# A change to a kernel

A Trainium2 kernel in Tile. Each change is traced through the code before it is run; then its result is given, and at the end why.

## The inputs

From the reference program:

~~~python
kernel_name = 'mk_decoder_preln_d2_seqx_r4_845cf4'
~~~

The reference program's inputs, by name, type and shape:

~~~text
x: float32 [8, 112, 512]
ctx_512: float32 [8, 375, 128]
L0_attn_Wq: float32 [512, 2048]
L0_attn_bq: float32 [2048]
L0_attn_Wk: float32 [512, 512]
L0_attn_bk: float32 [512]
L0_attn_Wv: float32 [512, 512]
L0_attn_bv: float32 [512]
L0_attn_Wo: float32 [2048, 512]
L0_attn_bo: float32 [512]
L0_attn_sinks: float32 [32]
L0_xattn_Wq: float32 [2048, 512]
L0_xattn_w_kc_q: float32 [16, 128, 384]
L0_xattn_w_kc_kv: float32 [16, 128, 128]
L0_xattn_W_qr: float32 [16, 384, 64]
L0_xattn_W_kr: float32 [16, 128, 64]
L0_xattn_Wo: float32 [512, 2048]
L0_ffn_w_fc: float32 [2048, 512]
L0_ffn_w_proj: float32 [512, 2048]
L1_attn_Wq: float32 [2048, 512]
L1_attn_Wk: float32 [512, 512]
L1_attn_Wv: float32 [512, 512]
L1_attn_Wo: float32 [512, 2048]
L1_xattn_Wq: float32 [512, 512]
L1_xattn_Wkv_expand: float32 [1024, 128]
L1_xattn_Wout: float32 [512, 512]
L1_ffn_Wg: float32 [2, 512, 8]
L1_ffn_bg: float32 [2, 8]
L1_ffn_Wup: float32 [6, 512, 256]
L1_ffn_bup: float32 [6, 256]
L1_ffn_Wsw: float32 [6, 256, 256]
L1_ffn_bsw: float32 [6, 256]
L1_ffn_Wdn: float32 [6, 256, 512]
L1_ffn_bdn: float32 [6, 512]
L1_ffn_Wsu: float32 [512, 512]
L1_ffn_bsu: float32 [512]
L1_ffn_Wsa: float32 [256, 256]
L1_ffn_bsa: float32 [256]
L1_ffn_Wsd: float32 [512, 512]
L1_ffn_bsd: float32 [512]
~~~

## The kernel

This version passes the check below.

~~~python
from contextlib import ExitStack
import numpy as np
import concourse.bass as bass
import concourse.tile as tile
from concourse import mybir
from concourse._compat import with_exitstack
F32 = mybir.dt.float32
AF = mybir.ActivationFunctionType
ALU = mybir.AluOpType
AX = mybir.AxisListType
P = 128
NB, T, D = 8, 112, 512
NC = D // P
HB = NB // 2
HT = HB * T
L, LC, NLC = 375, 125, 3
DCTX = 128
NEG = -1.0e30
G = 4
_CONSTS = {}
def _constants():
    f = np.float32
    def rope(layer, e, width):
        sign = np.where(np.arange(P) % width < width // 2, f(-1.0), f(1.0))[:, None]
        cos, sin, scale = np.cos(e).astype(f), np.sin(e).astype(f) * sign, f(width**-0.5)
        return {
            f"cosk{layer}": cos, f"sink{layer}": sin, f"cosq{layer}": cos * scale, f"sinq{layer}": sin * scale,
        }
    def freqs(n, dim):
        inv = (f(1.0) / f(10000.0) ** (np.arange(0, dim, 2, dtype=f) / f(dim))).astype(f)
        return np.arange(n, dtype=f)[:, None] * inv[None, :]
    def tall(a):
        out = np.zeros((P, a.shape[1]), f)
        out[: a.shape[0]] = a
        return out
    f0 = freqs(T, 64)
    e0 = np.concatenate([f0, f0], 1)
    e0 = np.concatenate([e0, e0], 1).T
    e1 = np.repeat(freqs(T, 128), 2, axis=1).T
    ek = np.repeat(freqs(L, DCTX), 2, axis=1)
    ck, sk = np.cos(ek).astype(f), np.sin(ek).astype(f)
    sk[:, : DCTX // 2] *= f(-1.0)
    def rows(a):
        return a.reshape(NLC, LC, DCTX).transpose(1, 0, 2).reshape(LC, NLC * DCTX)
    i, j = np.arange(T)[:, None], np.arange(T)[None, :]
    m0 = np.where((j > i) | (i - j >= 64), f(NEG), f(0.0)).astype(f)
    m1 = np.where(j > i, f(NEG), f(0.0)).astype(f)
    before = np.tile((np.arange(8)[None, :] < np.arange(8)[:, None]).astype(f).reshape(1, 64), (P, 1))
    parts = {
        "ident": np.eye(P, dtype=f),
        **rope(0, e0, 64),
        **rope(1, e1, 128),
        "mask0": tall(m0),
        "mask1": tall(m1),
        "before": before,
        "coskv": tall(rows(ck)),
        "sinkv": tall(rows(sk)),
        "ones": np.ones((P, P), f),
    }
    at, out = 0, []
    for name, a in parts.items():
        _CONSTS[name] = (at, a.shape[1])
        at += a.shape[1]
        out.append(a)
    return np.ascontiguousarray(np.concatenate(out, 1))
_COLS = {"bq": 16, "bk": 4, "bup": 12, "bsw": 12, "bsu": 4, "bsa": 2}
_ROWS = {"bv": 512, "bo": 512, "sinks": 32, "bg": 16}
def _spans(widths):
    at, out = 0, {}
    for k, n in widths.items():
        out[k] = (at, n)
        at += n
    return out, at
def _tiles(w):
    n = w.shape[0] // D
    return w.reshape(n, NC, P, D).transpose(0, 2, 1, 3).reshape(n, P, NC * D)
def _column_tiles(w):
    n = w.shape[1] // D
    return w.reshape(NC, P, n, D).transpose(2, 1, 0, 3).reshape(n, P, NC * D)
def _layout(a):
    out = {"x": a["x"], "ctx": a["ctx_512"], "consts": _constants()}
    wq = a["L0_attn_Wq"].reshape(D, 4, 2, 4, 64).transpose(0, 1, 3, 2, 4).reshape(D, 2048)
    bq = a["L0_attn_bq"].reshape(4, 2, 4, 64).transpose(0, 2, 1, 3).reshape(16, P)
    wo = a["L0_attn_Wo"].reshape(4, 2, 4, 64, D).transpose(0, 2, 1, 3, 4).reshape(2048, D)
    out["a_q"], out["a_o"] = _column_tiles(wq), _tiles(wo)
    out["a_kv"] = np.concatenate([_tiles(a["L0_attn_Wk"]), _tiles(a["L0_attn_Wv"])], 0)
    out["b_q"] = a["L0_xattn_Wq"].reshape(4, 4, P, D).transpose(0, 2, 1, 3).reshape(4, P, 4 * D)
    out["b_o"] = a["L0_xattn_Wo"].T.reshape(4, 4, P, D).transpose(0, 2, 1, 3).reshape(4, P, 4 * D)
    kcq = a["L0_xattn_w_kc_q"].reshape(4, 4, P, 3, P).transpose(0, 4, 1, 3, 2)
    out["b_kcq"] = kcq.reshape(4, P, 4 * 3 * P)
    qr = a["L0_xattn_W_qr"].reshape(4, 4, 3, P, 64).transpose(0, 3, 1, 2, 4)
    out["b_qr"] = qr.reshape(4, P, 4 * 3 * 64)
    kr = a["L0_xattn_W_kr"].reshape(4, 4, P, 64).transpose(0, 3, 1, 2)
    out["b_kr"] = kr.reshape(4, 64, 4 * P)
    kckv = a["L0_xattn_w_kc_kv"].reshape(4, 4, P, P).transpose(0, 2, 1, 3)
    out["b_kckv"] = kckv.reshape(4, P, 4 * P)
    out["c_w"] = np.concatenate([_column_tiles(a["L0_ffn_w_fc"].T), _tiles(a["L0_ffn_w_proj"].T)], 0)
    out["d_q"], out["d_o"] = _column_tiles(a["L1_attn_Wq"].T), _tiles(a["L1_attn_Wo"].T)
    out["d_kv"] = np.concatenate([_tiles(a["L1_attn_Wk"].T), _tiles(a["L1_attn_Wv"].T)], 0)
    out["e_qo"] = np.concatenate([_tiles(a["L1_xattn_Wq"].T), _tiles(a["L1_xattn_Wout"].T)], 0)
    out["e_kv"] = a["L1_xattn_Wkv_expand"].T
    up = a["L1_ffn_Wup"].reshape(3, 2, D, 256).transpose(0, 2, 1, 3).reshape(3, D, D)
    up = np.concatenate([up, a["L1_ffn_Wsu"][None]], 0)
    out["f_up"] = up.reshape(4, NC, P, D).transpose(0, 2, 1, 3).reshape(4, P, NC * D)
    dn = np.concatenate([a["L1_ffn_Wdn"].reshape(1536, D), a["L1_ffn_Wsd"]], 0)
    out["f_dn"] = _tiles(dn)
    sw = np.concatenate([a["L1_ffn_Wsw"], a["L1_ffn_Wsa"][None]], 0)
    out["f_sw"] = sw.reshape(7, 2, P, 256).transpose(2, 0, 1, 3).reshape(P, 14 * 256)
    out["f_g"] = a["L1_ffn_Wg"].reshape(2, NC, P, 8).transpose(2, 0, 1, 3).reshape(P, 64)
    out["f_bd"] = np.concatenate([a["L1_ffn_bdn"], a["L1_ffn_bsd"][None]], 0)
    cols = [bq, a["L0_attn_bk"], a["L1_ffn_bup"], a["L1_ffn_bsw"], a["L1_ffn_bsu"], a["L1_ffn_bsa"]]
    out["cols"] = np.concatenate([c.reshape(-1, P) for c in cols], 0).T
    rows = [a["L0_attn_bv"], a["L0_attn_bo"], a["L0_attn_sinks"], a["L1_ffn_bg"]]
    out["rows"] = np.concatenate([r.reshape(1, -1) for r in rows], 1)
    return {k: np.ascontiguousarray(v) for k, v in out.items()}
@with_exitstack
def decoder(ctx: ExitStack, tc: tile.TileContext, i: dict, out: bass.AP):
    nc = tc.nc
    cpool = ctx.enter_context(tc.tile_pool(name="cpool", bufs=1))
    wpool = ctx.enter_context(tc.tile_pool(name="wpool", bufs=8))
    xpool = ctx.enter_context(tc.tile_pool(name="xpool", bufs=2))
    spool = ctx.enter_context(tc.tile_pool(name="spool", bufs=4))
    x = cpool.tile([T, NB, D], F32, name="x")
    for b in range(NB):
        nc.sync.dma_start(out=x[:, b, :], in_=i["x"][b])
    consts = cpool.tile([P, i["consts"].shape[1]], F32, name="consts")
    nc.scalar.dma_start(out=consts, in_=i["consts"])
    def const(name, parts=P):
        at, n = _CONSTS[name]
        return consts[:parts, at : at + n]
    ident = const("ident")
    spans, n = _spans(_COLS)
    cols = cpool.tile([P, n], F32, name="cols")
    nc.scalar.dma_start(out=cols, in_=i["cols"])
    def col(name, k):
        return cols[:, spans[name][0] + k : spans[name][0] + k + 1]
    rspans, n = _spans(_ROWS)
    rows = cpool.tile([T, n], F32, name="rows")
    nc.scalar.dma_start(out=rows, in_=i["rows"].partition_broadcast(T))
    def row(name):
        return rows[:, rspans[name][0] : rspans[name][0] + rspans[name][1]]
    eps5 = cpool.tile([P, 1], F32, name="eps5")
    nc.vector.memset(eps5, 1e-5)
    eps6 = cpool.tile([P, 1], F32, name="eps6")
    nc.vector.memset(eps6, 1e-6)
    ctxT = cpool.tile([P, NB, T], F32, name="ctxT")
    def weight(src, name):
        t = wpool.tile([P, 4, D], F32, tag="w", name=name)
        nc.sync.dma_start(out=t.rearrange("p a b -> p (a b)"), in_=src)
        return t
    def mm(psum, name):
        return psum.tile([P, D], F32, tag="mm", name=name)
    def accumulate(ps, pairs):
        for k, (lhsT, rhs) in enumerate(pairs):
            nc.tensor.matmul(ps, lhsT, rhs, start=(k == 0), stop=(k == len(pairs) - 1))
    def bcols(b):
        return slice((b % HB) * T, (b % HB + 1) * T)
    def norm_scale(mv, eps, n, name):
        rstd = spool.tile([T, n], F32, tag="rstd", name=f"rstd_{name}")
        nc.scalar.activation(rstd, mv[:, :, 1], AF.Sqrt, bias=eps[:T])
        nc.vector.reciprocal(rstd, rstd)
        return rstd
    def layernorm(srcs, dsts, eps, name):
        n = len(srcs)
        mv = spool.tile([T, n, 2], F32, tag="mv", name=f"mv_{name}")
        for k, s in enumerate(srcs):
            st = spool.tile([T, 6], F32, tag="st", name=f"st_{name}_{k}")
            nc.vector.bn_stats(st, s)
            nc.vector.bn_aggr(mv[:, k, :], st)
        rstd = norm_scale(mv, eps, n, name)
        for k, (s, d) in enumerate(zip(srcs, dsts)):
            nc.vector.tensor_scalar(d, s, mv[:, k, 0:1], rstd[:, k : k + 1], ALU.subtract, ALU.mult)
    def transposed(psum, src, dst, name, tag="t"):
        pt = psum.tile([P, D], F32, tag=tag, name=f"pt_{name}")
        for c in range(NC):
            nc.tensor.transpose(pt[:, c * T : (c + 1) * T], src[:, c * P : (c + 1) * P], ident[:T, :T])
        nc.scalar.copy(dst, pt[:, :HT].rearrange("p (c t) -> p c t", c=NC))
    def normed_halves(pool, psum, name, tag="t"):
        halves = []
        for hf in range(2):
            xT = xpool.tile([P, NC, HT], F32, tag="xT", name=f"xT_{name}_{hf}")
            bs = range(hf * HB, (hf + 1) * HB)
            xn = [pool.tile([T, D], F32, tag="xn", name=f"xn_{name}_{b}") for b in bs]
            layernorm([x[:, b, :] for b in bs], xn, eps5, f"{name}_{hf}")
            for k, b in enumerate(bs):
                transposed(psum, xn[k], xT[:, :, bcols(b)], f"{name}_{b}", tag)
            halves.append(xT)
        return halves
    def softmax(pool, heads, n, scale, mask, sink, name):
        p = pool.tile([T, 4, n], F32, tag="p", name=f"p_{name}")
        nmax = spool.tile([T, 4], F32, tag="nmax", name=f"nmax_{name}")
        total = spool.tile([T, 4], F32, tag="total", name=f"total_{name}")
        if len(heads) == 1:
            ps = heads[0]
            if mask is not None:
                nc.vector.scalar_tensor_tensor(
                    p, ps, scale, mask.unsqueeze(1).to_broadcast([T, 4, n]), ALU.mult, ALU.add
                )
                src, scale = p, 1.0
            else:
                src = ps
            if sink is None:
                nc.vector.tensor_reduce(nmax, src, AX.X, ALU.max, negate=True)
            else:
                nc.vector.tensor_reduce(nmax, src, AX.X, ALU.max)
                nc.vector.tensor_tensor(nmax, nmax, sink, ALU.max)
                nc.vector.tensor_scalar(nmax, nmax, -1.0, None, ALU.mult)
            if scale != 1.0:
                nc.vector.tensor_scalar(nmax, nmax, scale, None, ALU.mult)
            for h in range(4):
                nc.scalar.activation(
                    p[:, h, :], src[:, h, :], AF.Exp, bias=nmax[:, h : h + 1], scale=scale,
                    accum_out=total[:, h : h + 1],
                )
        else:
            for h in range(4):
                ps = heads[h]()
                nc.vector.tensor_reduce(nmax[:, h : h + 1], ps, AX.X, ALU.max, negate=True)
                nc.scalar.activation(
                    p[:, h, :], ps, AF.Exp, bias=nmax[:, h : h + 1], scale=1.0, accum_out=total[:, h : h + 1]
                )
        if sink is not None:
            es = spool.tile([T, 4], F32, tag="es", name=f"es_{name}")
            nc.vector.tensor_tensor(es, sink, nmax, ALU.add)
            nc.scalar.activation(es, es, AF.Exp)
            nc.vector.tensor_tensor(total, total, es, ALU.add)
        nc.vector.reciprocal(total, total)
        nc.gpsimd.tensor_tensor(p, p, total.unsqueeze(2).to_broadcast([T, 4, n]), ALU.mult)
        return p
    def probs_transposed(pool, psum, p, name):
        pt = psum.tile([P, D], F32, tag="t", name=f"ppt_{name}")
        for h in range(4):
            nc.tensor.transpose(pt[:T, h * T : (h + 1) * T], p[:, h, :], ident[:T, :T])
        pT = pool.tile([T, 4 * T], F32, tag="pT", name=f"pT_{name}")
        nc.vector.tensor_copy(pT, pt[:T, : 4 * T])
        return pT
    def project_out(psum, b, pairs, name):
        ps = mm(psum, f"po_{name}_{b}")
        accumulate(ps[:T, :], pairs)
        nc.vector.tensor_tensor(x[:, b, :], x[:, b, :], ps[:T, :], ALU.add)
    def self_attention(layer, psum):
        l0 = layer == 0
        key = "ad"[layer]
        width = 64 if l0 else 128
        half = width // 2
        with tc.tile_pool(name=f"at{layer}", bufs=2, reuse_waits="tile") as pool:
            wk = weight(i[f"{key}_kv"][0], f"wk{layer}")
            wv = weight(i[f"{key}_kv"][1], f"wv{layer}")
            xT = normed_halves(pool, psum, f"at{layer}", "mm")
            v = pool.tile([T, NB, D], F32, tag="v", bufs=1, name=f"v{layer}")
            for b in range(NB):
                ps = mm(psum, f"pv{layer}_{b}")
                accumulate(ps[:T, :], [(xT[b // HB][:, c, bcols(b)], wv[:, c, :]) for c in range(NC)])
                if l0:
                    nc.vector.tensor_tensor(v[:, b, :], ps[:T, :], row("bv"), ALU.add)
                    nc.gpsimd.tensor_tensor(x[:, b, :], x[:, b, :], row("bo"), ALU.add)
                else:
                    nc.vector.tensor_copy(v[:, b, :], ps[:T, :])
            def roped(dst, w, at, xh, bias, which, name):
                cos, sin = (
                    const(f"{n}{which}{layer}").unsqueeze(1).to_broadcast([P, HB, T]) for n in ("cos", "sin")
                )
                ps = mm(psum, f"pr_{name}")
                accumulate(ps[:, :HT], [(w[:, c, at : at + P], xh[:, c, :]) for c in range(NC)])
                raw = pool.tile([P, HT], F32, tag="raw", bufs=3, name=f"raw_{name}")
                if bias is None:
                    nc.scalar.copy(raw, ps[:, :HT])
                else:
                    nc.scalar.activation(raw, ps[:, :HT], AF.Identity, bias=bias)
                turned = pool.tile([P, HT], F32, tag="turned", bufs=3, name=f"turned_{name}")
                for at in range(0, P, half):
                    other = at ^ half
                    nc.sync.dma_start(out=turned[at : at + half, :], in_=raw[other : other + half, :])
                by_batch = lambda t: t.rearrange("p (b t) -> p b t", b=HB)
                nc.gpsimd.tensor_tensor(by_batch(dst), by_batch(raw), cos, ALU.mult)
                nc.vector.tensor_tensor(by_batch(turned), by_batch(turned), sin, ALU.mult)
                nc.gpsimd.tensor_tensor(dst, dst, turned, ALU.add)
            def attend(g, units, qT, kT, oT, nm):
                ps = psum.tile([P, 8, P], F32, tag="s", bufs=1, name=f"ps_{nm}")
                for h in range(4):
                    for u, (b, s) in enumerate(units):
                        at = slice(s * width, (s + 1) * width)
                        nc.tensor.matmul(
                            ps[:T, 4 * u + h, :T], qT[at, h, bcols(b)], kT[at, bcols(b)], start=True, stop=True
                        )
                n = T + 1 if l0 else T
                p = pool.tile([T, 8, n], F32, tag="p", name=f"p_{nm}")
                src = ps[:T, :, :T]
                if l0:
                    nc.gpsimd.tensor_copy(p[:, :, T], row("sinks")[:, 8 * g : 8 * g + 8])
                    nc.vector.tensor_tensor(
                        p[:, :, :T], src, const("mask0", T).unsqueeze(1).to_broadcast([T, 8, T]), ALU.add
                    )
                    src = p
                nmax = spool.tile([T, 8], F32, tag="nmax", name=f"nmax_{nm}")
                nc.vector.tensor_reduce(nmax, src, AX.X, ALU.max, negate=True)
                total = spool.tile([T, 8], F32, tag="total", name=f"total_{nm}")
                for h in range(8):
                    nc.scalar.activation(
                        p[:, h, :], src[:, h, :], AF.Exp, bias=nmax[:, h : h + 1], accum_out=total[:, h : h + 1]
                    )
                nc.vector.reciprocal(total, total)
                nc.gpsimd.tensor_tensor(
                    p[:, :, :T], p[:, :, :T], total.unsqueeze(2).to_broadcast([T, 8, T]), ALU.mult
                )
                pt = psum.tile([P, 8, P], F32, tag="t", bufs=1, name=f"ppt_{nm}")
                for h in range(8):
                    nc.tensor.transpose(pt[:T, h, :T], p[:, h, :T], ident[:T, :T])
                pT = pool.tile([T, 8, T], F32, tag="pT", name=f"pT_{nm}")
                nc.vector.tensor_copy(pT, pt[:T, :, :T])
                banks = 1 if l0 else 2
                po = psum.tile([P, banks, D], F32, tag="o", bufs=2 // banks, name=f"po_{nm}")
                for u, (b, s) in enumerate(units):
                    at, kv = slice(s * width, (s + 1) * width), g * (P // width) + s
                    nc.tensor.matmul(
                        po[at, 0 if l0 else u, :HT], v[:, b, kv * width : (kv + 1) * width],
                        pT[:, 4 * u : 4 * u + 4, :].rearrange("p h q -> p (h q)"), start=True, stop=True,
                    )
                for u, b in enumerate(sorted({b for b, _ in units})):
                    nc.scalar.copy(oT[:, :, bcols(b)], po[:, u, :HT].rearrange("p (h q) -> p h q", h=4))
            for g in range(G):
                wq = weight(i[f"{key}_q"][g], f"wq{layer}_{g}")
                wo = weight(i[f"{key}_o"][g], f"wo{layer}_{g}")
                if g % 2 == 0:
                    wos, oTs = [], []
                wos.append(wo)
                for hf in range(2):
                    nm = f"{layer}_{g}_{hf}"
                    kT = pool.tile([P, HT], F32, tag="kT", name=f"kT_{nm}")
                    roped(kT, wk, g * P, xT[hf], col("bk", g) if l0 else None, "k", f"k_{nm}")
                    qT = pool.tile([P, 4, HT], F32, tag="qT", name=f"qT_{nm}")
                    for c in range(4):
                        roped(qT[:, c, :], wq, c * P, xT[hf], col("bq", 4 * g + c) if l0 else None, "q", f"q_{nm}_{c}")
                    if g % 2 == 0:
                        oTs.append(pool.tile([P, 8, HT], F32, tag="oT", name=f"oT_{nm}"))
                    oT = oTs[hf]
                    bs = list(range(hf * HB, (hf + 1) * HB))
                    units = [[(b, 0), (b, 1)] for b in bs] if l0 else [[(b, 0), (b + 1, 0)] for b in bs[::2]]
                    for k, unit in enumerate(units):
                        attend(g, unit, qT, kT, oT[:, 4 * (g % 2) : 4 * (g % 2) + 4, :], f"{nm}_{k}")
                    if g % 2:
                        for b in bs:
                            project_out(
                                psum, b, [(oT[:, c, bcols(b)], wos[c // 4][:, c % 4, :]) for c in range(8)], nm
                            )
    def folded_weights(pool, psum, g):
        wq = weight(i["b_q"][g], f"bq_{g}")
        woT = weight(i["b_o"][g], f"bo_{g}")
        kcq = pool.tile([P, 4, 3, P], F32, tag="kcq", bufs=1, name=f"kcq_{g}")
        nc.sync.dma_start(out=kcq.rearrange("p a b c -> p (a b c)"), in_=i["b_kcq"][g])
        qr = pool.tile([P, 4, 3, 64], F32, tag="qr", bufs=1, name=f"qr_{g}")
        nc.sync.dma_start(out=qr.rearrange("p a b c -> p (a b c)"), in_=i["b_qr"][g])
        kr = pool.tile([64, 4, P], F32, tag="kr", bufs=1, name=f"kr_{g}")
        nc.sync.dma_start(out=kr.rearrange("p a b -> p (a b)"), in_=i["b_kr"][g])
        kckv = pool.tile([P, 4, P], F32, tag="kckv", bufs=1, name=f"kckv_{g}")
        nc.sync.dma_start(out=kckv.rearrange("p a b -> p (a b)"), in_=i["b_kckv"][g])
        ps = mm(psum, f"pB_{g}")
        for h in range(4):
            accumulate(ps[:64, h * P : (h + 1) * P], [(qr[:, h, c, :], kcq[:, h, c, :]) for c in range(3)])
        rk = pool.tile([64, 4, P], F32, tag="rk", bufs=1, name=f"rk_{g}")
        nc.vector.tensor_copy(rk.rearrange("p a b -> p (a b)"), ps[:64, :])
        ps = mm(psum, f"pA_{g}")
        for h in range(4):
            nc.tensor.matmul(ps[:, h * P : (h + 1) * P], rk[:, h, :], kr[:, h, :], start=True, stop=True)
        kd = pool.tile([P, 4, P], F32, tag="kd", bufs=1, name=f"kd_{g}")
        nc.vector.tensor_copy(kd.rearrange("p a b -> p (a b)"), ps)
        m = wpool.tile([P, NC, D], F32, tag="w", name=f"m_{g}")
        for c in range(NC):
            ps = mm(psum, f"pM_{g}_{c}")
            for h in range(4):
                nc.tensor.matmul(
                    ps[:, h * P : (h + 1) * P], wq[:, h, c * P : (c + 1) * P], kd[:, h, :], start=True, stop=True
                )
            nc.scalar.copy(m[:, c, :], ps)
        vo = wpool.tile([P, 4, D], F32, tag="w", name=f"vo_{g}")
        for h in range(4):
            ps = mm(psum, f"pV_{g}_{h}")
            nc.tensor.matmul(ps, kckv[:, h, :], woT[:, h, :], start=True, stop=True)
            nc.vector.tensor_copy(vo[:, h, :], ps)
        return m, vo
    def load_context(pool, psum, kv, kvT):
        cosk = const("coskv", LC).rearrange("p (c d) -> p c d", c=NLC)
        sink = const("sinkv", LC).rearrange("p (c d) -> p c d", c=NLC)
        hd = DCTX // 2
        for b in range(NB):
            raw = pool.tile([LC, NLC, DCTX], F32, tag="raw", bufs=2, name=f"ctx_{b}")
            nc.sync.dma_start(out=raw, in_=i["ctx"][b].rearrange("(c p) d -> p c d", p=LC))
            by = pool.tile([LC, NLC, DCTX], F32, tag="by", bufs=1, name=f"ctxr_{b}")
            nc.gpsimd.tensor_tensor(by[:, :, :hd], raw[:, :, hd:], sink[:, :, :hd], ALU.mult)
            nc.gpsimd.tensor_tensor(by[:, :, hd:], raw[:, :, :hd], sink[:, :, hd:], ALU.mult)
            nc.vector.tensor_tensor(kv[:, b], raw, cosk, ALU.mult)
            nc.vector.tensor_tensor(kv[:, b], kv[:, b], by, ALU.add)
            pt = psum.tile([P, D], F32, tag="t", name=f"pkv_{b}")
            for c in range(NLC):
                nc.tensor.transpose(pt[:, c * LC : (c + 1) * LC], kv[:, b, c, :], ident[:LC, :LC])
            nc.tensor.transpose(pt[:, L : L + T], raw[:T, 0, :], ident[:T, :T])
            nc.scalar.copy(kvT[:, b, :], pt[:, :L])
            nc.vector.tensor_copy(ctxT[:, b, :], pt[:, L : L + T])
    def cross_attention_0(psum):
        with tc.tile_pool(name="xa0", bufs=2) as pool:
            kv = pool.tile([LC, NB, NLC, DCTX], F32, tag="kv", bufs=1, name="kv")
            kvT = pool.tile([P, NB, L], F32, tag="kvT", bufs=1, name="kvT")
            load_context(pool, psum, kv, kvT)
            xT = normed_halves(pool, psum, "xa0")
            for g in range(G):
                m, vo = folded_weights(pool, psum, g)
                for hf in range(2):
                    nm = f"x0_{g}_{hf}"
                    uT = pool.tile([P, 4, HT], F32, tag="uT", bufs=1, name=f"uT_{nm}")
                    for h in range(4):
                        ps = mm(psum, f"pu_{nm}_{h}")
                        accumulate(
                            ps[:, :HT], [(m[:, c, h * P : (h + 1) * P], xT[hf][:, c, :]) for c in range(NC)]
                        )
                        nc.scalar.copy(uT[:, h, :], ps[:, :HT])
                    oT = pool.tile([P, 4, HT], F32, tag="oT", bufs=1, name=f"oT_{nm}")
                    for b in range(hf * HB, (hf + 1) * HB):
                        def scores(h, b=b):
                            ps = psum.tile([P, D], F32, tag="s", name=f"ps_{nm}_{b}_{h}")
                            nc.tensor.matmul(ps[:T, :L], uT[:, h, bcols(b)], kvT[:, b, :], start=True, stop=True)
                            return ps[:T, :L]
                        p = softmax(
                            pool, [lambda h=h: scores(h) for h in range(4)], L, 1.0, None, None, f"{nm}_{b}"
                        )
                        po = psum.tile([P, D], F32, tag="o", name=f"po_{nm}_{b}")
                        for c in range(NLC):
                            pt = psum.tile([P, D], F32, tag="t", name=f"ppt_{nm}_{b}_{c}")
                            for h in range(4):
                                nc.tensor.transpose(
                                    pt[:LC, h * T : (h + 1) * T], p[:, h, c * LC : (c + 1) * LC], ident[:T, :T]
                                )
                            pT = pool.tile([LC, 4 * T], F32, tag="pT", name=f"pT_{nm}_{b}_{c}")
                            nc.vector.tensor_copy(pT, pt[:LC, : 4 * T])
                            nc.tensor.matmul(
                                po[:, : 4 * T], kv[:, b, c, :], pT, start=(c == 0), stop=(c == NLC - 1)
                            )
                        nc.scalar.copy(oT[:, :, bcols(b)], po[:, : 4 * T].rearrange("p (h q) -> p h q", h=4))
                    for b in range(hf * HB, (hf + 1) * HB):
                        project_out(psum, b, [(oT[:, h, bcols(b)], vo[:, h, :]) for h in range(4)], nm)
    def ternarize(pool, psum, ws, name):
        part = spool.tile([P, 4], F32, tag="tern", name=f"part_{name}")
        for k, w in enumerate(ws):
            nc.vector.tensor_reduce(part[:, k : k + 1], w, AX.XY, ALU.add, apply_absolute_value=True)
        one = spool.tile([P, 1], F32, tag="tern1", name=f"one_{name}")
        nc.vector.tensor_reduce(one, part, AX.X, ALU.add)
        ps = mm(psum, f"pg_{name}")
        nc.tensor.matmul(ps[:, 0:1], const("ones"), one, start=True, stop=True)
        gamma = pool.tile([P, 1], F32, tag=f"gamma_{name}", bufs=1, name=f"gamma_{name}")
        nc.vector.tensor_scalar(gamma, ps[:, 0:1], 1.0 / (4 * D * D), None, ALU.mult)
        up = spool.tile([P, 1], F32, tag="up", name=f"up_{name}")
        nc.vector.tensor_scalar(up, gamma, 1e-6, 0.5, ALU.add, ALU.mult)
        down = spool.tile([P, 1], F32, tag="down", name=f"down_{name}")
        nc.vector.tensor_scalar(down, up, -1.0, None, ALU.mult)
        for k, w in enumerate(ws):
            for c in range(4):
                low = pool.tile([P, D], F32, tag="low", name=f"low_{name}_{k}_{c}")
                nc.vector.tensor_scalar(low, w[:, c, :], down, None, ALU.is_lt)
                nc.vector.scalar_tensor_tensor(w[:, c, :], w[:, c, :], up, low, ALU.is_gt, ALU.subtract)
        return gamma
    def quantize(v, name):
        lim = float(np.float32(128.0 - 1e-6))
        g = spool.tile([T, 1], F32, tag="qg", name=f"qg_{name}")
        nc.vector.tensor_reduce(g, v, AX.X, ALU.max, apply_absolute_value=True)
        r = spool.tile([T, 1], F32, tag="qr", name=f"qr_{name}")
        nc.vector.reciprocal(r, g)
        nc.vector.tensor_scalar(r, r, 128.0, None, ALU.mult)
        nc.vector.tensor_scalar(g, g, 1.0 / 128.0, None, ALU.mult)
        nc.vector.tensor_scalar(v, v, r, lim, ALU.mult, ALU.min)
        nc.vector.tensor_scalar(v, v, -lim, g, ALU.max, ALU.mult)
    def ffn_0(psum):
        with tc.tile_pool(name="ff0", bufs=2) as pool:
            w = [weight(i["c_w"][k], f"cw_{k}") for k in range(8)]
            w1, w2 = w[:4], w[4:]
            g1 = ternarize(pool, psum, w1, "fc")
            g2 = ternarize(pool, psum, w2, "proj")
            for hf in range(2):
                bs = list(range(hf * HB, (hf + 1) * HB))
                y = [pool.tile([T, D], F32, tag="y", bufs=5, name=f"y_{b}") for b in bs]
                layernorm([x[:, b, :] for b in bs], y, eps5, f"ff0y_{hf}")
                layernorm(y, y, eps6, f"ff0z_{hf}")
                for k, b in enumerate(bs):
                    quantize(y[k], f"y_{b}")
                    yT = pool.tile([P, NC, T], F32, tag="yT", name=f"yT_{b}")
                    transposed(psum, y[k], yT, f"ff0_{b}")
                    h = pool.tile([T, 4 * D], F32, tag="h", name=f"h_{b}")
                    st = spool.tile([T, 4, 6], F32, tag="hst", name=f"hst_{b}")
                    for n in range(4):
                        ps = mm(psum, f"ph_{b}_{n}")
                        accumulate(ps[:T, :], [(yT[:, c, :], w1[n][:, c, :]) for c in range(NC)])
                        nc.scalar.activation(h[:, n * D : (n + 1) * D], ps[:T, :], AF.Gelu, scale=g1[:T])
                        nc.vector.bn_stats(st[:, n, :], h[:, n * D : (n + 1) * D])
                    mv = spool.tile([T, 1, 2], F32, tag="hmv", name=f"hmv_{b}")
                    nc.vector.bn_aggr(mv[:, 0, :], st.rearrange("p a b -> p (a b)"))
                    rstd = norm_scale(mv, eps6, 1, f"h_{b}")
                    nc.vector.tensor_scalar(h, h, mv[:, 0, 0:1], rstd, ALU.subtract, ALU.mult)
                    quantize(h, f"h_{b}")
                    hT = pool.tile([P, 4, NC, T], F32, tag="hT", name=f"hT_{b}")
                    for n in range(4):
                        transposed(psum, h[:, n * D : (n + 1) * D], hT[:, n], f"ff0h_{b}_{n}")
                    po = psum.tile([P, D], F32, tag="o", name=f"po_ff0_{b}")
                    accumulate(po[:T, :], [(hT[:, n, c, :], w2[n][:, c, :]) for n in range(4) for c in range(NC)])
                    nc.vector.scalar_tensor_tensor(x[:, b, :], po[:T, :], g2[:T], x[:, b, :], ALU.mult, ALU.add)
    def cross_attention_1(psum):
        with tc.tile_pool(name="xa1", bufs=2) as pool:
            wq = weight(i["e_qo"][0], "eq")
            wo = weight(i["e_qo"][1], "eo")
            wkv = pool.tile([P, 2 * D], F32, tag="wkv", bufs=1, name="wkv")
            nc.sync.dma_start(out=wkv, in_=i["e_kv"])
            kT = pool.tile([P, 4, NB, T], F32, tag="kT", bufs=1, name="ekT")
            for c in range(4):
                for hf in range(2):
                    ps = mm(psum, f"pek_{c}_{hf}")
                    nc.tensor.matmul(
                        ps[:, :HT], wkv[:, c * P : (c + 1) * P],
                        ctxT[:, hf * HB : (hf + 1) * HB, :].rearrange("p b t -> p (b t)"), start=True, stop=True,
                    )
                    nc.scalar.copy(
                        kT[:, c, hf * HB : (hf + 1) * HB, :].rearrange("p b t -> p (b t)"), ps[:, :HT]
                    )
            v = pool.tile([T, NB, D], F32, tag="v", bufs=1, name="ev")
            for b in range(NB):
                ps = mm(psum, f"pev_{b}")
                nc.tensor.matmul(ps[:T, :], ctxT[:, b, :], wkv[:, D:], start=True, stop=True)
                nc.vector.tensor_copy(v[:, b, :], ps[:T, :])
            xT = normed_halves(pool, psum, "xa1")
            for hf in range(2):
                qT = pool.tile([P, 4, HT], F32, tag="qT", name=f"eqT_{hf}")
                for c in range(4):
                    ps = mm(psum, f"peq_{hf}_{c}")
                    accumulate(ps[:, :HT], [(wq[:, k, c * P : (c + 1) * P], xT[hf][:, k, :]) for k in range(NC)])
                    nc.scalar.copy(qT[:, c, :], ps[:, :HT])
                for b in range(hf * HB, (hf + 1) * HB):
                    po = psum.tile([P, D], F32, tag="o", name=f"peo_{b}")
                    for s in range(4):
                        at = slice(32 * s, 32 * s + 32)
                        ps = psum.tile([P, D], F32, tag="s", name=f"pes_{b}_{s}")
                        for c in range(4):
                            nc.tensor.matmul(
                                ps[:T, c * T : (c + 1) * T], qT[at, c, bcols(b)], kT[at, c, b, :], start=True, stop=True
                            )
                        p = softmax(
                            pool, [ps[:T, : 4 * T].rearrange("p (h k) -> p h k", h=4)], T, 32**-0.5,
                            const("mask1", T), None, f"e_{b}_{s}",
                        )
                        pT = probs_transposed(pool, psum, p, f"e_{b}_{s}")
                        for c in range(4):
                            nc.tensor.matmul(
                                po[at, c * T : (c + 1) * T], v[:, b, c * P + 32 * s : c * P + 32 * s + 32],
                                pT[:, c * T : (c + 1) * T], start=True, stop=True,
                            )
                    oT = pool.tile([P, 4, T], F32, tag="oT", name=f"eoT_{b}")
                    nc.scalar.copy(oT, po[:, : 4 * T].rearrange("p (h q) -> p h q", h=4))
                    project_out(psum, b, [(oT[:, c, :], wo[:, c, :]) for c in range(4)], "e")
    def ffn_1(psum):
        with tc.tile_pool(name="ff1", bufs=2) as pool:
            up = [weight(i["f_up"][g], f"fup_{g}") for g in range(G)]
            dn = [weight(i["f_dn"][g], f"fdn_{g}") for g in range(G)]
            sw = pool.tile([P, 7, 2, 256], F32, tag="sw", bufs=1, name="sw")
            nc.sync.dma_start(out=sw.rearrange("p a b c -> p (a b c)"), in_=i["f_sw"])
            wg = pool.tile([P, 2, NC, 8], F32, tag="wg", bufs=1, name="wg")
            nc.sync.dma_start(out=wg.rearrange("p a b c -> p (a b c)"), in_=i["f_g"])
            bd = pool.tile([7, D], F32, tag="bd", bufs=1, name="bd")
            nc.sync.dma_start(out=bd, in_=i["f_bd"])
            res = pool.tile([T, NB, D], F32, tag="res", bufs=1, name="res")
            nxt = pool.tile([T, NB, D], F32, tag="nxt", bufs=1, name="nxt")
            for hf in range(2):
                bs = range(hf * HB, (hf + 1) * HB)
                layernorm([x[:, b, :] for b in bs], [res[:, b, :] for b in bs], eps5, f"ff1_{hf}")
            for b in range(NB):
                nc.gpsimd.tensor_tensor(x[:, b, :], x[:, b, :], res[:, b, :], ALU.add)
            def route(j, xT):
                pg = psum.tile([P, D], F32, tag="s", name=f"pgate_{j}")
                for b in range(NB):
                    accumulate(
                        pg[:T, 8 * b : 8 * b + 8],
                        [(xT[b // HB][:, c, bcols(b)], wg[:, j, c, :]) for c in range(NC)],
                    )
                gate = pool.tile([T, NB, 8], F32, tag="gate", name=f"gate_{j}")
                nc.vector.tensor_tensor(
                    gate, pg[:T, : 8 * NB].rearrange("p (b e) -> p b e", b=NB),
                    row("bg")[:, 8 * j : 8 * j + 8].unsqueeze(1).to_broadcast([T, NB, 8]), ALU.add,
                )
                shape = [T, NB, 8, 8]
                mine, other = gate.unsqueeze(3).to_broadcast(shape), gate.unsqueeze(2).to_broadcast(shape)
                more = pool.tile(shape, F32, tag="more", bufs=1, name=f"more_{j}")
                same = pool.tile(shape, F32, tag="same", bufs=1, name=f"same_{j}")
                nc.vector.tensor_tensor(more, other, mine, ALU.is_gt)
                nc.vector.tensor_tensor(same, other, mine, ALU.is_equal)
                before = const("before", T).rearrange("p (e f) -> p e f", e=8).unsqueeze(1).to_broadcast(shape)
                nc.vector.tensor_tensor(same, same, before, ALU.mult)
                nc.vector.tensor_tensor(more, more, same, ALU.add)
                w = pool.tile([T, NB, 8], F32, tag="wr", name=f"wr_{j}")
                nc.vector.tensor_reduce(w, more, AX.X, ALU.add)
                nc.vector.tensor_scalar(w, w, 5.5, None, ALU.is_lt)
                top = spool.tile([T, NB], F32, tag="top", name=f"top_{j}")
                nc.vector.tensor_reduce(top, gate, AX.X, ALU.max)
                nc.vector.tensor_tensor(gate, gate, top.unsqueeze(2).to_broadcast([T, NB, 8]), ALU.subtract)
                nc.scalar.activation(gate, gate, AF.Exp)
                nc.vector.tensor_tensor(w, w, gate, ALU.mult)
                nc.vector.tensor_reduce(top, w, AX.X, ALU.add)
                nc.vector.reciprocal(top, top)
                nc.vector.tensor_tensor(w, w, top.unsqueeze(2).to_broadcast([T, NB, 8]), ALU.mult)
                nc.vector.memset(w[:, :, 6:7], 1.0)
                nc.vector.memset(w[:, :, 7:8], 0.0)
                wT = pool.tile([8, NB, T], F32, tag="wT", name=f"wT_{j}")
                for hf in range(2):
                    pt = psum.tile([P, D], F32, tag="t", name=f"pwT_{j}_{hf}")
                    for k in range(HB):
                        nc.tensor.transpose(pt[:8, k * T : (k + 1) * T], w[:, hf * HB + k, :], ident[:T, :T])
                    nc.scalar.copy(
                        wT[:, hf * HB : (hf + 1) * HB, :], pt[:8, :HT].rearrange("p (b t) -> p b t", b=HB)
                    )
                return w, wT
            for j in range(2):
                src, dst, base = (res, nxt, res) if j == 0 else (nxt, x, x)
                xT = []
                for hf in range(2):
                    t = xpool.tile([P, NC, HT], F32, tag="xT", name=f"xT_ff1_{j}_{hf}")
                    for b in range(hf * HB, (hf + 1) * HB):
                        transposed(psum, src[:, b, :], t[:, :, bcols(b)], f"ff1_{j}_{b}")
                    xT.append(t)
                w, wT = route(j, xT)
                for g in [3, 0, 1, 2]:
                    shared = g == 3
                    for hf in range(2):
                        bs = range(hf * HB, (hf + 1) * HB)
                        h3 = pool.tile([P, 4, HT], F32, tag="h3", name=f"h3_{j}_{g}_{hf}")
                        for e in range(2):
                            nm = f"{j}_{g}_{hf}_{e}"
                            n = 2 * g + e
                            h1 = pool.tile([P, 2, HT], F32, tag="h1", name=f"h1_{nm}")
                            for c in range(2):
                                ps = mm(psum, f"pf1_{nm}_{c}")
                                at = e * 256 + c * P
                                accumulate(
                                    ps[:, :HT], [(up[g][:, k, at : at + P], xT[hf][:, k, :]) for k in range(NC)]
                                )
                                bias = col("bsu", 2 * e + c) if shared else col("bup", 2 * n + c)
                                nc.scalar.activation(h1[:, c, :], ps[:, :HT], AF.Identity, bias=bias)
                            for c in range(2):
                                ps = mm(psum, f"pf2_{nm}_{c}")
                                wi = 6 if shared else n
                                accumulate(
                                    ps[:, :HT],
                                    [(sw[:, wi, k, c * P : (c + 1) * P], h1[:, k, :]) for k in range(2)],
                                )
                                s = pool.tile([P, HT], F32, tag="silu", name=f"silu_{nm}_{c}")
                                bias = col("bsa", c) if shared else col("bsw", 2 * n + c)
                                nc.scalar.activation(s, ps[:, :HT], AF.Silu, bias=bias)
                                nc.gpsimd.tensor_tensor(h3[:, 2 * e + c, :], s, h1[:, c, :], ALU.mult)
                            if not shared:
                                for b in bs:
                                    po = psum.tile([P, D], F32, tag="o", name=f"po_{nm}_{b}")
                                    accumulate(
                                        po[:T, :],
                                        [(h3[:, 2 * e + c, bcols(b)], dn[g][:, 2 * e + c, :]) for c in range(2)],
                                    )
                                    nc.vector.scalar_tensor_tensor(
                                        dst[:, b, :], po[:T, :], w[:, b, n : n + 1], dst[:, b, :], ALU.mult, ALU.add
                                    )
                        if shared:
                            for b in bs:
                                po = psum.tile([P, D], F32, tag="o", name=f"po_{j}_{g}_{b}")
                                accumulate(
                                    po[:T, :],
                                    [(h3[:, c, bcols(b)], dn[g][:, c, :]) for c in range(4)] + [(wT[:7, b, :], bd)],
                                )
                                nc.vector.tensor_tensor(dst[:, b, :], base[:, b, :], po[:T, :], ALU.add)
    stages = [
        lambda psum: self_attention(0, psum), cross_attention_0, ffn_0,
        lambda psum: self_attention(1, psum), cross_attention_1, ffn_1,
    ]
    for k, stage in enumerate(stages):
        with tc.tile_pool(name=f"psum{k}", bufs=2, space=bass.MemoryType.PSUM, reuse_waits="tile") as psum:
            stage(psum)
    for b in range(NB):
        nc.sync.dma_start(out=out[b], in_=x[:, b, :])
def kernel(**inputs):
    import concourse.bacc as bacc
    from concourse.bass_utils import run_bass_kernel_spmd
    arrays = _layout({k: np.asarray(v) for k, v in inputs.items()})
    nc = bacc.Bacc("TRN2", target_bir_lowering=False, num_devices=1)
    args = {
        k: nc.dram_tensor(f"in_{k}_dram", a.shape, mybir.dt.from_np(a.dtype), kind="ExternalInput").ap()
        for k, a in arrays.items()
    }
    out = nc.dram_tensor("out_0_dram", (NB, T, D), F32, kind="ExternalOutput").ap()
    with tile.TileContext(nc) as tc:
        decoder(tc, args, out)
    r = run_bass_kernel_spmd(nc, [{f"in_{k}_dram": a for k, a in arrays.items()}], core_ids=[0])
    return r.results[0]["out_0_dram"]
~~~

## The check

Each version is built for the chip and then run in the instruction-level simulator with its race detector on. The run must end, and the outputs must be finite and agree with the reference within bounds. A version can fail by a data race, a semaphore race, a deadlock, NaN or inf, wrong values, a read of memory that it has not written, or a refusal by the build. The simulator fills memory that was never written with NaN and refuses most reads of bytes that still belong to an earlier tile. Tile gives a tile its slot at its first write; tiles of one tag take their slots in the order in which the code first writes them, while other ready work may be reordered; a deadlock over slots is found when the kernel is built.

## Change 1, to the kernel above

~~~diff
--- before.py
+++ after.py
@@ -5,6 +5,7 @@
 from concourse import mybir
 from concourse._compat import with_exitstack
 F32 = mybir.dt.float32
+F32R = mybir.dt.float32r
 AF = mybir.ActivationFunctionType
 ALU = mybir.AluOpType
 AX = mybir.AxisListType
@@ -117,7 +118,7 @@
 def decoder(ctx: ExitStack, tc: tile.TileContext, i: dict, out: bass.AP):
     nc = tc.nc
     cpool = ctx.enter_context(tc.tile_pool(name="cpool", bufs=1))
-    wpool = ctx.enter_context(tc.tile_pool(name="wpool", bufs=8))
+    wpool = ctx.enter_context(tc.tile_pool(name="wpool", bufs=6))
     xpool = ctx.enter_context(tc.tile_pool(name="xpool", bufs=2))
     spool = ctx.enter_context(tc.tile_pool(name="spool", bufs=4))
     x = cpool.tile([T, NB, D], F32, name="x")
@@ -437,9 +438,10 @@
                         nc.scalar.copy(oT[:, :, bcols(b)], po[:, : 4 * T].rearrange("p (h q) -> p h q", h=4))
                     for b in range(hf * HB, (hf + 1) * HB):
                         project_out(psum, b, [(oT[:, h, bcols(b)], vo[:, h, :]) for h in range(4)], nm)
-    def ternarize(pool, psum, ws, name):
+    def ternarize(pool, psum, src, name):
+        raw = [weight(src[k], f"{name}_{k}") for k in range(4)]
         part = spool.tile([P, 4], F32, tag="tern", name=f"part_{name}")
-        for k, w in enumerate(ws):
+        for k, w in enumerate(raw):
             nc.vector.tensor_reduce(part[:, k : k + 1], w, AX.XY, ALU.add, apply_absolute_value=True)
         one = spool.tile([P, 1], F32, tag="tern1", name=f"one_{name}")
         nc.vector.tensor_reduce(one, part, AX.X, ALU.add)
@@ -451,55 +453,97 @@
         nc.vector.tensor_scalar(up, gamma, 1e-6, 0.5, ALU.add, ALU.mult)
         down = spool.tile([P, 1], F32, tag="down", name=f"down_{name}")
         nc.vector.tensor_scalar(down, up, -1.0, None, ALU.mult)
-        for k, w in enumerate(ws):
+        signs = []
+        for k, w in enumerate(raw):
+            t = pool.tile([P, 4, D], F32R, tag=f"sign_{name}", bufs=4, name=f"sign_{name}_{k}")
             for c in range(4):
                 low = pool.tile([P, D], F32, tag="low", name=f"low_{name}_{k}_{c}")
                 nc.vector.tensor_scalar(low, w[:, c, :], down, None, ALU.is_lt)
-                nc.vector.scalar_tensor_tensor(w[:, c, :], w[:, c, :], up, low, ALU.is_gt, ALU.subtract)
-        return gamma
-    def quantize(v, name):
-        lim = float(np.float32(128.0 - 1e-6))
-        g = spool.tile([T, 1], F32, tag="qg", name=f"qg_{name}")
-        nc.vector.tensor_reduce(g, v, AX.X, ALU.max, apply_absolute_value=True)
-        r = spool.tile([T, 1], F32, tag="qr", name=f"qr_{name}")
+                nc.vector.scalar_tensor_tensor(t[:, c, :], w[:, c, :], up, low, ALU.is_gt, ALU.subtract)
+            signs.append(t)
+        return signs, gamma
+    def centred_scale(mv, high, low, n, name):
+        g = spool.tile([T, n], F32, tag="qg", name=f"qg_{name}")
+        nc.vector.tensor_tensor(high, high, mv[:, :, 0], ALU.subtract)
+        nc.vector.tensor_tensor(low, mv[:, :, 0], low, ALU.subtract)
+        nc.vector.tensor_tensor(g, high, low, ALU.max)
+        r = spool.tile([T, n], F32, tag="qr", name=f"qr_{name}")
+        nc.vector.tensor_scalar(g, g, 1.0 / 128.0, None, ALU.mult)
         nc.vector.reciprocal(r, g)
-        nc.vector.tensor_scalar(r, r, 128.0, None, ALU.mult)
-        nc.vector.tensor_scalar(g, g, 1.0 / 128.0, None, ALU.mult)
-        nc.vector.tensor_scalar(v, v, r, lim, ALU.mult, ALU.min)
-        nc.vector.tensor_scalar(v, v, -lim, g, ALU.max, ALU.mult)
+        return g, r
+    LIM = float(np.float32(128.0 - 1e-6))
+    def split_transposed(pool, psum, src, bufs, name):
+        pt = psum.tile([P, D], F32, tag="t", name=f"pt_{name}")
+        for c in range(NC):
+            nc.tensor.transpose(pt[:, c * T : (c + 1) * T], src[:, c * P : (c + 1) * P], ident[:T, :T])
+        top = pool.tile([P, NC, T], F32R, tag="top_" + name[0], bufs=bufs, name=f"top_{name}")
+        rest = pool.tile([P, NC, T], F32R, tag="rest_" + name[0], bufs=bufs, name=f"rest_{name}")
+        flat = lambda t: t.rearrange("p c t -> p (c t)")
+        nc.scalar.copy(flat(top), pt[:, :HT])
+        nc.vector.tensor_tensor(flat(rest), pt[:, :HT], flat(top).bitcast(F32), ALU.subtract)
+        return top, rest
     def ffn_0(psum):
-        with tc.tile_pool(name="ff0", bufs=2) as pool:
-            w = [weight(i["c_w"][k], f"cw_{k}") for k in range(8)]
-            w1, w2 = w[:4], w[4:]
-            g1 = ternarize(pool, psum, w1, "fc")
-            g2 = ternarize(pool, psum, w2, "proj")
+        with tc.tile_pool(name="ff0", bufs=2, reuse_waits="tile") as pool:
+            w1, g1 = ternarize(pool, psum, i["c_w"], "fc")
+            w2, g2 = ternarize(pool, psum, i["c_w"][4:], "proj")
             for hf in range(2):
                 bs = list(range(hf * HB, (hf + 1) * HB))
-                y = [pool.tile([T, D], F32, tag="y", bufs=5, name=f"y_{b}") for b in bs]
-                layernorm([x[:, b, :] for b in bs], y, eps5, f"ff0y_{hf}")
-                layernorm(y, y, eps6, f"ff0z_{hf}")
+                mv = spool.tile([T, HB, 2], F32, tag="mv", name=f"mv_ff0_{hf}")
+                high = spool.tile([T, HB], F32, tag="yhigh", name=f"yhigh_{hf}")
+                low = spool.tile([T, HB], F32, tag="ylow", name=f"ylow_{hf}")
                 for k, b in enumerate(bs):
-                    quantize(y[k], f"y_{b}")
-                    yT = pool.tile([P, NC, T], F32, tag="yT", name=f"yT_{b}")
-                    transposed(psum, y[k], yT, f"ff0_{b}")
+                    st = spool.tile([T, 6], F32, tag="st", name=f"st_ff0_{b}")
+                    nc.vector.bn_stats(st, x[:, b, :])
+                    nc.vector.bn_aggr(mv[:, k, :], st)
+                    nc.vector.tensor_reduce(high[:, k : k + 1], x[:, b, :], AX.X, ALU.max)
+                    nc.vector.tensor_reduce(low[:, k : k + 1], x[:, b, :], AX.X, ALU.min)
+                yg, yr = centred_scale(mv, high, low, HB, f"y_{hf}")
+                r5 = norm_scale(mv, eps5, HB, f"ff0y_{hf}")
+                nc.vector.tensor_tensor(yg, yg, r5, ALU.mult)
+                nc.vector.tensor_tensor(r5, r5, r5, ALU.mult)
+                nc.vector.tensor_tensor(mv[:, :, 1], mv[:, :, 1], r5, ALU.mult)
+                r6 = norm_scale(mv, eps6, HB, f"ff0z_{hf}")
+                nc.vector.tensor_tensor(yg, yg, r6, ALU.mult)
+                nc.vector.tensor_scalar(yg, yg, g1[:T], None, ALU.mult)
+                for k, b in enumerate(bs):
+                    y = pool.tile([T, D], F32, tag="y", name=f"y_{b}")
+                    nc.vector.tensor_scalar(
+                        y, x[:, b, :], mv[:, k, 0:1], yr[:, k : k + 1], ALU.subtract, ALU.mult
+                    )
+                    nc.vector.tensor_scalar(y, y, LIM, -LIM, ALU.min, ALU.max)
+                    parts = split_transposed(pool, psum, y, 2, f"y_{b}")
                     h = pool.tile([T, 4 * D], F32, tag="h", name=f"h_{b}")
                     st = spool.tile([T, 4, 6], F32, tag="hst", name=f"hst_{b}")
+                    hhigh = spool.tile([T, 4], F32, tag="hhigh", name=f"hhigh_{b}")
+                    hlow = spool.tile([T, 4], F32, tag="hlow", name=f"hlow_{b}")
                     for n in range(4):
                         ps = mm(psum, f"ph_{b}_{n}")
-                        accumulate(ps[:T, :], [(yT[:, c, :], w1[n][:, c, :]) for c in range(NC)])
-                        nc.scalar.activation(h[:, n * D : (n + 1) * D], ps[:T, :], AF.Gelu, scale=g1[:T])
-                        nc.vector.bn_stats(st[:, n, :], h[:, n * D : (n + 1) * D])
-                    mv = spool.tile([T, 1, 2], F32, tag="hmv", name=f"hmv_{b}")
-                    nc.vector.bn_aggr(mv[:, 0, :], st.rearrange("p a b -> p (a b)"))
-                    rstd = norm_scale(mv, eps6, 1, f"h_{b}")
-                    nc.vector.tensor_scalar(h, h, mv[:, 0, 0:1], rstd, ALU.subtract, ALU.mult)
-                    quantize(h, f"h_{b}")
-                    hT = pool.tile([P, 4, NC, T], F32, tag="hT", name=f"hT_{b}")
+                        accumulate(ps[:T, :], [(p[:, c, :], w1[n][:, c, :]) for c in range(NC) for p in parts])
+                        hn = h[:, n * D : (n + 1) * D]
+                        nc.scalar.activation(hn, ps[:T, :], AF.Gelu, scale=yg[:, k : k + 1])
+                        nc.vector.bn_stats(st[:, n, :], hn)
+                        nc.vector.tensor_reduce(hhigh[:, n : n + 1], hn, AX.X, ALU.max)
+                        nc.vector.tensor_reduce(hlow[:, n : n + 1], hn, AX.X, ALU.min)
+                    hmv = spool.tile([T, 1, 2], F32, tag="hmv", name=f"hmv_{b}")
+                    nc.vector.bn_aggr(hmv[:, 0, :], st.rearrange("p a b -> p (a b)"))
+                    ends = spool.tile([T, 2], F32, tag="ends", name=f"ends_{b}")
+                    nc.vector.tensor_reduce(ends[:, 0:1], hhigh, AX.X, ALU.max)
+                    nc.vector.tensor_reduce(ends[:, 1:2], hlow, AX.X, ALU.min)
+                    hg, hr = centred_scale(hmv, ends[:, 0:1], ends[:, 1:2], 1, f"h_{b}")
+                    shift = spool.tile([T, 1], F32, tag="shift", name=f"shift_{b}")
+                    nc.vector.tensor_scalar(shift, hmv[:, 0, 0:1], hr, -1.0, ALU.mult, ALU.mult)
+                    po = psum.tile([P, D], F32, tag="o", name=f"po_ff0_{b}")
+                    pairs = []
                     for n in range(4):
-                        transposed(psum, h[:, n * D : (n + 1) * D], hT[:, n], f"ff0h_{b}_{n}")
-                    po = psum.tile([P, D], F32, tag="o", name=f"po_ff0_{b}")
-                    accumulate(po[:T, :], [(hT[:, n, c, :], w2[n][:, c, :]) for n in range(4) for c in range(NC)])
-                    nc.vector.scalar_tensor_tensor(x[:, b, :], po[:T, :], g2[:T], x[:, b, :], ALU.mult, ALU.add)
+                        hn = h[:, n * D : (n + 1) * D]
+                        nc.scalar.activation(hn, hn, AF.Identity, bias=shift, scale=hr)
+                        nc.vector.tensor_scalar(hn, hn, LIM, -LIM, ALU.min, ALU.max)
+                        parts = split_transposed(pool, psum, hn, 4, f"h_{b}_{n}")
+                        pairs += [(p[:, c, :], w2[n][:, c, :]) for c in range(NC) for p in parts]
+                    accumulate(po[:T, :], pairs)
+                    rstd = norm_scale(hmv, eps6, 1, f"h_{b}")
+                    nc.vector.tensor_scalar(hg, hg, rstd, g2[:T], ALU.mult, ALU.mult)
+                    nc.vector.scalar_tensor_tensor(x[:, b, :], po[:T, :], hg, x[:, b, :], ALU.mult, ALU.add)
     def cross_attention_1(psum):
         with tc.tile_pool(name="xa1", bufs=2) as pool:
             wq = weight(i["e_qo"][0], "eq")
~~~

### Trace

1. The diff in order:
   - Header: adds the name `F32R`.
   - `wpool`: tag `w`, tiles of [P, 4, D] F32 (8192 bytes per partition), goes from `bufs=8` to `bufs=6` for every stage.
   - `ternarize`: loads its own four raw tiles under tag `w`; writes signs to new tiles `sign_fc` / `sign_proj`, `bufs=4`, F32R.
   - `quantize` becomes `centred_scale` (tags `qg`, `qr`, now n wide) and `LIM`.
   - New `split_transposed`: PSUM tag `t`, tiles `top_y`, `rest_y`, `top_h`, `rest_h`.
   - `ffn_0`: statistics folded into `yg`, `yr`, `hg`, `hr`, `shift`; new small `spool` tags; the matmul operands become F32R; the pool gains `reuse_waits="tile"`.
   - `cross_attention_1` and `ffn_1` are not altered.

2. New operands. `nc.vector.tensor_tensor(flat(rest), pt[:, :HT], flat(top).bitcast(F32), ALU.subtract)` has one PSUM input and one SBUF input; the Trainium skill's PSUM page allows VectorE at most one tensor input from PSUM. `top` is written by `nc.scalar.copy` before that read. The matmul pairs have both sides F32R: `top`/`rest` [P, T] against signs [P, D], 512 fp32 columns, one bank. `shift` is a pointer and an immediate in one `tensor_scalar`. The Trainium skill does not state a rule against an F32R output on these engines, and the tiles feeding the F32R matmuls are all produced with that dtype. Nothing here fails on the printed lines.

3. Who writes the new names? `high` and `low` get columns k = 0..3 from the reduces before `centred_scale` reads them. `mv[:, k, :]` is filled by `bn_aggr` for all four k first. `ends[:, 0:1]` and `ends[:, 1:2]` are both written before use. `hst` gets four blocks before its `bn_aggr`. All sign tiles receive c = 0..3. `pairs` has 4 × 4 × 2 = 32 entries, so `start` falls on entry 0 and `stop` on entry 31. Every read has an earlier writer.

4. Small slot questions. Does `yg` survive the `hg` tiles? Tag `qg` has 4 slots, and the sequence is yg0, hg(0), hg(1), hg(2), hg(3). The fifth first write comes after the Gelu of b = 3, the last read of yg0, and hg(0) is also done by then. `yr` is last read by the y of b = 3, before the fifth `qr` write. `top_h` has 4 slots and one b keeps four alive until `accumulate`; the next b waits for those matmuls, which need nothing later. These rotations advance.

5. Space during `ffn_0`, in bytes per partition, with small tiles padded to 32:
   - `cpool`: x 16384, consts 2208 columns = 8832, cols 224, rows 4288, ctxT 3584, two eps 64; sum 33376.
   - `wpool`: 6 × 8192 = 49152. `xpool`: 2 × 7168 = 14336.
   - `spool`: 19 tags of 32 plus `hst` 96 = 704, times 4 = 2816.
   - `ff0`: signs 65536, low 4096, y 4096, h 16384, top_y and rest_y 7168, top_h and rest_h 14336, gammas 64; sum 111680.
   Total 211360. The Trainium skill's SBUF page gives about 208 KiB usable, so about 1,500 bytes remain. It fits narrowly. PSUM takes `mm` 2, `t` 2 and `o` 2, six of eight banks.

6. Now the six slots of tag `w`, stage by stage. In `self_attention`, wk and wv stay to the end; at g = 0 wq0 and wo0 arrive, at g = 1 wq1 and wo1, with wo0 kept in `wos` for `project_out`. That is 2 + 4 = 6, exactly full. At g = 2, wq2 takes the slot of wq0, whose reads ended in g = 0, and wo2 needs one more that wq1 or wo0 gives after g = 1. At g = 3 the same count holds. In `cross_attention_0` one g needs wq, woT, m and vo, four. Both stages proceed.

7. `ffn_0`: `ternarize(..., "fc")` takes four raw tiles, and `"proj"` takes four more. Proj tiles 0 and 1 can use the two other slots; 2 and 3 wait for fc raw tiles, which are last read when `sign_fc` is written. That writing needs `gamma` from the fc tiles alone, so slots return. `cross_attention_1` needs wq and wo, two.

8. `ffn_1`: `up = [weight(i["f_up"][g], f"fup_{g}") for g in range(G)]` and then `dn = [weight(i["f_dn"][g], f"fdn_{g}") for g in range(G)]`. First writes run fup_0..3, fdn_0, fdn_1, which fill slots 1 to 6. fdn_2 is the seventh, fdn_3 the eighth. Could an earlier stage's tile yield a slot? At most it frees the six already counted.

9. When does one of the six come free? `up[g]` is read in `for j in range(2)` over `[3, 0, 1, 2]`, so every `up` has its last read at j = 1. `dn[0]` and `dn[1]` are also last read at j = 1. At j = 1, `src` is `nxt` and the xT transposes read it. `nxt` is first written at j = 0, g = 3 by `nc.vector.tensor_tensor(dst[:, b, :], base[:, b, :], po[:T, :], ALU.add)`, whose `po` reads `dn[g][:, c, :]` with g = 3, namely fdn_3.

10. So fdn_3 needs a slot; the slot needs a j = 1 read to finish; that read's `xT` comes from `nxt`; `nxt` needs fdn_3. Could reordering help? The edges are data dependencies through `nxt` and slot releases, so no schedule breaks the cycle. At j = 0 even the g = 2 experts need fdn_2, with the same result.

11. Forecast: the operands, written bytes and space of the new `ffn_0` close. The certain fault lies in the unaltered `ffn_1`, which keeps eight `w` tiles alive across both j while the pool now has six. The slot cycle is expected to be reported as a deadlock when the kernel is built.

Verdict before the run: it deadlocks (chance of passing: 3 in 100).

### Result

The version deadlocked.

~~~text
DeadlockException: Deadlock detected!
Tile fdn_2_8959 (needed by I-8960, InstDMACopy from kernel.py::150) is waiting for a slot of tag 'w' of pool 'wpool' (bufs=6); all of that tag's slots are held by fdn_0_8955, fdn_1_8957, fup_0_8947, fup_1_8949, fup_2_8951, fup_3_8953.
Tile h3_0_0_0_9294 (needed by I-9313, InstTensorTensor from kernel.py::694) is waiting for a slot of tag 'h3' of pool 'ff1' (bufs=2); all of that tag's slots are held by h3_0_3_0_9136, h3_0_3_1_9215.
Tile silu_0_0_0_1_0_9352 (needed by I-9353, InstActivation from kernel.py::693) is waiting for a slot of tag 'silu' of pool 'ff1' (bufs=2); all of that tag's slots are held by silu_0_0_0_0_0_9311, silu_0_0_0_0_1_9317.
Tile pf1_0_0_1_0_0_9379 (needed by I-9380, InstMatmult from kernel.py::156) is waiting for a slot of tag 'mm' of pool 'psum5' (bufs=2); all of that tag's slots are held by pf2_0_0_0_1_0_9349, pf2_0_0_0_1_1_9355.
If the tiles on a line above must be live at the same time, raise bufs= for their tag or give some of them another tag.
  line 732, in kernel: with tile.TileContext(nc) as tc:
~~~

## Trying a fix

Steps 8 to 10 found it: fup_0 to fup_3, fdn_0 and fdn_1 hold all 6 slots, and fdn_2 waits with fdn_3 behind it. The h3, silu and mm lines follow. Two more homes are needed; bufs=8 would overflow ffn_0, so ff1 supplies them.

~~~diff
--- before.py
+++ after.py
@@ -599,5 +599,9 @@
         with tc.tile_pool(name="ff1", bufs=2) as pool:
             up = [weight(i["f_up"][g], f"fup_{g}") for g in range(G)]
-            dn = [weight(i["f_dn"][g], f"fdn_{g}") for g in range(G)]
+            dn = [weight(i["f_dn"][g], f"fdn_{g}") for g in range(2)]
+            for g in range(2, G):
+                t = pool.tile([P, 4, D], F32, tag="dn", bufs=2, name=f"fdn_{g}")
+                nc.sync.dma_start(out=t.rearrange("p a b -> p (a b)"), in_=i["f_dn"][g])
+                dn.append(t)
             sw = pool.tile([P, 7, 2, 256], F32, tag="sw", bufs=1, name="sw")
             nc.sync.dma_start(out=sw.rearrange("p a b c -> p (a b c)"), in_=i["f_sw"])
~~~

Six weights fill tag w and two fill tag dn, so all eight live through both j. With the extra 16384 bytes, ff1 takes 103168; cpool, wpool, xpool and spool take 99680. The total, 202848, is below about 208 KiB. The h3 tiles can then drain. The remaining risks lie in ffn_0: the F32R operands, whose acceptance and values the deadlock kept from being tested. Chance of passing: 82 in 100.

The patched version passed the check.

The pass confirms that two `dn` slots in `ff1` break the cycle, and that the new `ffn_0` is accepted with its F32R operands and space; the patched version was not run on a chip. The patch cures the fault for the check and keeps `bufs=6`. The space totals themselves were not printed by the run.

## Why change 1 failed

The deciding rule is that a tile waits at its first write for a free slot of its tag, and that a slot is free only after the last use of its holder. It comes from the check's text and the message. The failing lines of `ffn_1` also stand in the passing kernel, where `wpool` had `bufs=8` and so held all four `up` and all four `dn` tiles through both trips of `for j in range(2)`.

On a chip. The build stops while the instructions are being ordered, so no program exists and nothing reaches a chip.

The trace in hindsight. Steps 8 to 10 decided it and hold. Recounting step 5 gives 33376 + 49152 + 14336 + 2816 + 111680 = 211360, as written. Step 6 is false in part: `wv` is read only in the loop that fills `v`, before the loop over g, so only `wk` stays to the end, fewer than six `w` tiles must be alive at g = 1, and wo2 need not wait for wq1 or wo0; its conclusion that the stage proceeds holds. Step 2 rested the legality of the F32R outputs on the absence of a rule, which is weak support. The patched version keeps the new `ffn_0` unaltered, so its operands, written bytes and slot rotations passed the check.

To carry over. When a shared pool's `bufs` is lowered for one stage, count in every other stage the tiles of that tag that must be alive together, including those that a later loop trip reads again.
